# A change to a kernel

A Trainium2 kernel in raw Bass. Each change is traced through the code before it is run; then its result is given, and at the end why.

## The inputs

From the reference program:

~~~python
kernel_name = 'mk_cond_resid_d4_seqx_r4_29bfe0'
~~~

The reference program's inputs, by name, type and shape:

~~~text
x: float32 [64, 64, 256]
cond_1024: float32 [64, 256]
L0_cond_Wq: float32 [256, 256]
L0_cond_bq: float32 [256]
L0_cond_Wk_is: float32 [256, 256]
L0_cond_bk_is: float32 [256]
L0_cond_Wv_is: float32 [256, 256]
L0_cond_bv_is: float32 [256]
L0_cond_Wg: float32 [256, 1024]
L0_cond_bg: float32 [1024]
L0_cond_Wk_cs: float32 [256, 256]
L0_cond_bk_cs: float32 [256]
L0_cond_Wv_cs: float32 [256, 256]
L0_cond_bv_cs: float32 [256]
L0_cond_Wo_is: float32 [256, 256]
L0_cond_bo_is: float32 [256]
L0_cond_Wo_cs: float32 [256, 256]
L0_cond_bo_cs: float32 [256]
L0_cond_Wgate: float32 [512, 256]
L0_cond_bgate: float32 [256]
L0_cond_W1: float32 [256, 1024]
L0_cond_b1: float32 [1024]
L0_cond_W2: float32 [1024, 256]
L0_cond_b2: float32 [256]
L0_cond_ln1_g: float32 [256]
L0_cond_ln1_b: float32 [256]
L0_cond_ln2_g: float32 [256]
L0_cond_ln2_b: float32 [256]
L0_cond_Wout: float32 [256, 256]
L0_cond_bout: float32 [256]
L1_cond_Wx: float32 [256, 256]
L1_cond_Wh: float32 [256, 256]
L1_cond_b: float32 [256]
L2_cond_Wx: float32 [256, 1024]
L2_cond_Wh: float32 [256, 1024]
L2_cond_b: float32 [1024]
L3_cond_conv_b: float32 [256]
L3_cond_Wp: float32 [256, 128]
L3_cond_bp: float32 [128]
L3_cond_Ws: float32 [256, 64]
L3_cond_bs: float32 [64]
L3_cond_A_log: float32 [64]
L3_cond_dt_log: float32 [64]
L3_cond_Wo: float32 [64, 256]
L3_cond_bo: float32 [256]
~~~

## The kernel

This version passes the check below. Parts that the changes do not touch are left out, as marked.

~~~python
from contextlib import ExitStack
import concourse.bass as bass
from concourse import mybir
ALU = mybir.AluOpType
ACT = mybir.ActivationFunctionType
AX = mybir.AxisListType
F32 = mybir.dt.float32
BF16 = mybir.dt.bfloat16
P = 128
B, T, D = 64, 64, 256
H, DH, NK = 16, 16, 4
KT = D // P
HG = P // DH
CB = 8
CN = CB * T
NCH = B // CB
PAIRS = CB // 2
# ... lines 18 to 23 left out
def cond_resid_kernel(nc, a, out):
    ctx = ExitStack()
    with ctx:
        def sem(name):
            return ctx.enter_context(nc.semaphore(name))
        arena = ctx.enter_context(nc.sbuf_tensor("arena", [P, 52800], F32))
        psum = ctx.enter_context(nc.psum_tensor("psum", [P, 8, 512], F32))
        taken = [0]
        def carve(*dims):
            n = 1
            for d in dims:
                n *= d
            v = arena[:, taken[0]:taken[0] + n]
            taken[0] += n
            assert taken[0] <= 52800, taken[0]
            names = "abcd"[:len(dims)]
            if len(dims) == 1:
                return v
# ... lines 42 to 48 stand in the diff
        w_is = carve(KT, 2 * D)
        w_cs = carve(KT, 2 * D)
        w1 = carve(KT, FF)
# ... lines 52 to 59 left out
        kcsT = carve(KT, B, NK)
        kcs_bd = carve(KT, HG, CB * NK)
        vcs_rep = carve(PAIRS, D)
        vcs_bd = carve(PAIRS, D)
        v_bd = carve(CB, H // 2, 2, DH)
        e = carve(2 * 512)
        pT = carve(2 * PAIRS, P)
        contexts = carve(2 * KT, CN)
# ... lines 68 to 75 left out
        ffT = carve(KT, CN)
        hT = carve(FT, CN)
        xres = carve(KT, CN)
# ... lines 79 to 81 left out
        assert taken[0] <= overlay
        taken[0] = overlay
        zT, qT, kT = carve(KT, CN), carve(KT, CN), carve(KT, CN)
        k_bd = carve(KT, HG, CN)
# ... lines 86 to 91 left out
        condT = z_nat[:, 0, 0:KT * B].rearrange("p (k n) -> p k n", k=KT)
        gtT = z_nat[:, 1:3, :].rearrange("p a b -> p (a b)").rearrange("p (j k b) -> p j k b", j=NK, k=KT)
        vcs_nat = lnb[0:B]
        mask_f = x1_res[:, 1, 0:T]
        c_is, c_cs = cols[:, 32:34], cols[:, 34:36]
# ... lines 97 to 104 stand in the diff
        def col(name, k):
            c = COL[name] + k
            return cols[:, c:c + 1]
# ... lines 108 to 197 left out
        def count(value):
            return max(value, 0) if isinstance(value, int) else value
        def apart(eng):
            eng.sem_inc(passed, 1)
        def diag_rows(h):
            return slice(h * DH, (h + 1) * DH)
        kp = "(k p) n -> p k n"
        loads = []
        loads.append((wq, a["L0_cond_Wq"].rearrange(kp, p=P)))
        loads.append((wk, a["L0_cond_Wk_is"].rearrange(kp, p=P)))
        loads.append((wv, a["L0_cond_Wv_is"].rearrange(kp, p=P)))
        loads.append((zT, a["xT"].rearrange(kp, p=P)[:, :, 0:CN]))
        loads.append((cols[:, 0:NCOLS], a["cols0"]))
        first_loads, loads = loads, []
        loads.append((condT, a["condT"].rearrange(kp, p=P)))
        loads.append((wg, a["L0_cond_Wg"].rearrange(kp, p=P)))
        loads.append((bgc, a["bg_cols"]))
        loads.append((wvcs, a["L0_cond_Wv_cs"].rearrange(kp, p=P)))
        loads.append((wkcs, a["L0_cond_Wk_cs"].rearrange(kp, p=P)))
        loads.append((mask_f, a["mask"]))
        loads.append((hmask, a["hmask"]))
        loads.append((ident, a["ident"]))
        loads.append((vmask, a["vmask"]))
        cond_loads, loads = loads, []
        loads.append((w_is[:, :, 0:D], a["L0_cond_Wo_is"].rearrange(kp, p=P)))
        loads.append((w_cs[:, :, 0:D], a["L0_cond_Wo_cs"].rearrange(kp, p=P)))
        loads.append((wog_is, a["Wo_isT"].rearrange(kp, p=P)))
        loads.append((wog_cs, a["Wo_csT"].rearrange(kp, p=P)))
        loads.append((wgate, a["L0_cond_Wgate"].rearrange(kp, p=P)))
        gate_loads, loads = loads, []
        loads.append((w1, a["L0_cond_W1"].rearrange(kp, p=P)))
        loads.append((w2, a["L0_cond_W2"].rearrange(kp, p=P)))
        loads.append((wout, a["L0_cond_Wout"].rearrange(kp, p=P)))
        loads.append((ln1_g_row, a["L0_cond_ln1_g"].partition_broadcast(P)))
        loads.append((x1_b_row, a["L0_cond_ln1_b"].partition_broadcast(P)))
        loads.append((x1_res[:, 0, :], a["L0_cond_b2"].partition_broadcast(P)))
        loads.append((bias3[:, 2 * D:3 * D], a["L0_cond_bgate"].partition_broadcast(P)))
        LD_W = 16 * len(loads)
        LD_GATE = 16 * len(gate_loads)
# ... lines 237 to 255 stand in the diff
        cc, fc, ig, tc, h2n = carve(P), carve(P), carve(P), carve(P), carve(P)
        brow = carve(5 * D)
        bparts = carve(5 * D // 2).bitcast(BF16)
        bpart = carve(5 * D // 2).bitcast(BF16)
        ones = carve(B // 2).bitcast(BF16)
# ... lines 261 to 273 stand in the diff
        bpart_done = sem("bpart_done")
        brest_done = sem("brest_done")
# ... lines 276 to 288 left out
        tc_done = sem("tc_done")
        h2_done = sem("h2_done")
# ... lines 291 to 302 stand in the diff
        cvt_ps = sem("cvt_ps")
        cvt_done = sem("cvt_done")
# ... lines 305 to 311 left out
        v_done = sem("v_done")
        col3 = sem("col3")
# ... lines 314 to 330 stand in the diff
                step(t, t % 2)
            with eng.Fori(2, T // 2 - 1) as i:
# ... lines 333 to 338 left out
        def since(t, begin):
            return not isinstance(t, int) or t >= begin
        def sp_tail(sp):
            def load(landed, dst, src):
                sp.dma_start(dst, src).then_inc(landed, 16)
            sp.wait_ge(pv_ps, PAIRS * NCH)
            load(ld_bias, brow[:, 0:D], a["L1_cond_b"].partition_broadcast(P))
            load(ld_bias, brow[:, D:5 * D], a["L2_cond_b"].partition_broadcast(P))
            load(ld2, wx1, a["L1_cond_Wx"].rearrange(kp, p=P))
            load(ld2, wh1, a["L1_cond_Wh"].rearrange(kp, p=P))
            load(ld2, h1T, a["condT"].rearrange(kp, p=P))
            load(ld2, h2T, a["condT"].rearrange(kp, p=P))
            for k in range(KT):
# ... lines 352 to 394 stand in the diff
                return [psum[64 * h:64 * h + 64, bank, 0:n] for h in range(2)]
            def l1_x(t, r):
                pe.wait_ge(x1s_done, t + 1)
                pe.wait_ge(h1_done, count(t - 1))
                for h, o in enumerate(halves(r, P)):
                    mm(o, ones, bparts[:, h * P:(h + 1) * P], start=True, stop=False)
                for k in range(KT):
                    for h, o in enumerate(halves(r, P)):
                        mm(o, x1s[r][:, k, :], wx1[:, k, h * P:(h + 1) * P], start=False, stop=False)
            def l1_h(t, r):
                pe.wait_ge(h1t_done, t)
                for k in range(KT):
                    for h, o in enumerate(halves(r, P)):
                        x = mm(o, h1T[:, k, :], wh1[:, k, h * P:(h + 1) * P], start=False, stop=k == 1)
                x.then_inc(a1_ps, 1)
            def l2_part(r, k, src, w):
                for h in range(2):
                    x = mm(psum[64 * h:64 * h + 64, 2 + r, :], src[:, k, :], w[:, k, :, h * P:(h + 1) * P],
                           start=False, stop=w is wh2 and k == 1)
                return x
            def l2_bias(t, r):
                pe.wait_ge(x2_done, t + 1)
                pe.wait_ge(g_done, count(t - 1))
                bp = bparts[:, D:5 * D].rearrange("p (g n) -> p g n", g=4)
                for h in range(2):
                    mm(psum[64 * h:64 * h + 64, 2 + r, :], ones, bp[:, :, h * P:(h + 1) * P], start=True, stop=False)
# ... lines 421 to 424 left out
            def turn_h1(t):
# ... lines 426 to 428 left out
                pe.transpose(psum[:, 4, 0:P], h1n, ident).then_inc(h1t_ps, 1)
            def turn_h2(t):
                pe.wait_ge(h2_done, t + 1)
# ... lines 432 to 451 stand in the diff
                if before(t, T - 1):
                    turn_h1(t + 1)
                if before(t, T):
                    l2_part(r, 1, x2s[r], wx2)
                if since(t, 1):
# ... lines 457 to 462 stand in the diff
            l1_x(0, 0)
            l1_h(0, 0)
# ... lines 465 to 502 stand in the diff
                    n = 4 * j + g
                    h, i = g // 2, g % 2
                    pe.wait_ge(cvt_done, count(2 * (n - 1)))
                    for b in range(4):
                        q = h * 32 + j * CB + i * 4 + b
                        x = pe.transpose(psum[:, n % 2, b * P:(b + 1) * P], conv[:, :, q], ident)
# ... lines 509 to 511 left out
                if j > 1:
                    out_rows(4 * (j - 2) + 3)
# ... lines 514 to 520 stand in the diff
                            x = mm(psum[64 * h:64 * h + 64, 6 + w, :], wp[:, k, w * NS:(w + 1) * NS],
                                   cvT[h][:, k, :], start=k == 0, stop=k == 1)
# ... lines 523 to 525 left out
        def dve_tail(dve):
            tt = dve.tensor_tensor
            def cell(t):
# ... lines 529 to 531 left out
                tt(fc, ifo[:, 1, :], cc, ALU.mult).then_inc(fc_done, 1)
                dve.wait_ge(g_done, t + 1)
                tt(ig, ifo[:, 0, :], gg, ALU.mult).then_inc(ig_done, 1)
                dve.wait_ge(fc_done, t + 1)
                dve.wait_ge(ig_done, t + 1)
                tt(cc, fc, ig, ALU.add).then_inc(c_done, 1)
# ... lines 538 to 542 left out
            def layer1_out(t, r):
                dve.wait_ge(a2_ps, count(t - 1))
                dve.wait_ge(x3_done, count(t - 1))
                dve.wait_ge(x1s_done, t + 1)
                tt(x2s[r], h1T_ps, x1s[r], ALU.add).then_inc(x2_done, 1)
            def hidden(t, r):
                dve.wait_ge(tc_done, t + 1)
                dve.wait_ge(h2t_ps, t)
                tt(h2n, ifo[:, 2, :], tc, ALU.mult).then_inc(h2_done, 1)
                dve.wait_ge(h2t_ps, t + 1)
# ... lines 553 to 559 stand in the diff
            def step(t, r):
                if since(t, 1):
                    cell(t - 1)
                if before(t, T - 1):
                    copy_h1(t + 1)
                if since(t, 1):
# ... lines 566 to 575 stand in the diff
                                  ).then_inc(u_done, 1)
            dve.wait_ge(col3, 1)
            dve.scalar_tensor_tensor(out=cols3[:, 9:11], in0=cols3[:, 3:5], scalar=0.0, in1=cols3[:, 7:9],
                                     op0=ALU.max, op1=ALU.add).then_inc(col3, 1)
            dve.wait_ge(col3, 2)
            tt(cols3[:, 11:12], cols3[:, 9:10], cols3[:, 10:11], ALU.mult).then_inc(col3, 1)
            dve.wait_ge(col3, 3)
            dve.tensor_scalar(cols3[:, 12:13], cols3[:, 11:12], -1.0, 1.0, ALU.mult, ALU.add
                              ).then_inc(col3, 1)
            dve.wait_ge(u_ps, 4)
            dd = decay_data.rearrange("p (b t) -> p b t", t=T)
            dve.memset(dd, 1.0).then_inc(col3, 1)
            dve.wait_ge(col3, 5)
# ... lines 589 to 597 stand in the diff
                dve.wait_ge(ln_done, j + 1)
                dve.scalar_tensor_tensor(out=bt[:, r, :], in0=bt[:, r, :], scalar=0.0, in1=soft[:, r, :], op0=ALU.max,
                                         op1=ALU.add).then_inc(sp_done, 1)
            def drive(j):
                dve.wait_ge(sp_done, j + 1)
                dve.scalar_tensor_tensor(out=u[:, j, :], in0=u[:, j, :], scalar=cols3[:, 10:11], in1=bt[:, j % 2, :],
                                         op0=ALU.mult, op1=ALU.mult).then_inc(v_done, 1)
            def scan(j):
                dve.wait_ge(v_done, j + 1)
                dve.wait_ge(col3, 7)
                dve.wait_ge(yy_done, count(j - 1))
                dve.tensor_tensor_scan(st3[:, j % 2, :], decay_data, u[:, j, :], 0.0, ALU.mult, ALU.add
                                       ).then_inc(scan_done, 1)
            def read_out(j):
                dve.wait_ge(scan_done, j + 1)
# ... lines 613 to 663 stand in the diff
                a2 = psum[:, 2 + r, :].rearrange("p (g n) -> p g n", g=4)
                act.wait_ge(a2_ps, t + 1)
                act.wait_ge(h2_done, t)
                ac(ifo, a2[:, 0:3], ACT.Sigmoid).then_inc(ifo_done, 1)
                ac(gg, a2[:, 3], ACT.Tanh).then_inc(g_done, 1)
            def layer1(t, r):
                act.wait_ge(a1_ps, t + 1)
                act.wait_ge(h1t_ps, t)
                ac(h1n, psum[:, r, 0:P], ACT.Tanh).then_inc(h1_done, 1)
# ... lines 673 to 683 stand in the diff
                if before(t, T - 1):
# ... lines 685 to 707 stand in the diff
                act.wait_ge(sp_done, count(j - 1))
                log_part(soft[:, r, :], bt[:, r, :], j + 1).then_inc(ln_done, 1)
# ... lines 710 to 726 stand in the diff
                stage(t, t % 2)
            keep(0, 0)
            with pool.Fori(2, T // 2) as i:
                stage(2 * i, 0)
                keep(2 * i - 3, 1)
                stage(2 * i + 1, 1)
# ... lines 733 to 743 stand in the diff
            step(0, None, 1)
            step(1, 0, 2)
            with eng.Fori(2, NCH - 1) as c:
# ... lines 747 to 750 left out
        def _(sp):
            def load(landed, dst, src):
                sp.dma_start(dst, src).then_inc(landed, 16)
            def load_zt(n):
                sp.wait_ge(v_ps, 2 * n)
                apart(sp)
                load(ld_zt, zT, a["xT"].rearrange(kp, p=P)[:, :, bass.ds(n * CN, CN)])
            def load_vcs(c):
                apart(sp)
                src = vcs_dram.rearrange("j (i s) n -> s j i n", s=2)[:, :, bass.ds(c * PAIRS, PAIRS), :]
                for half in range(2):
                    for j in range(NK):
                        sp.dma_start(vcs_rep[64 * half + j:64 * half + 64:NK],
                                     src[half, j].unsqueeze(0).broadcast_to([H, PAIRS, D])).then_inc(ld_vcs, 16)
            def spread_k(c):
                sp.wait_ge(zero_done, 1)
                apart(sp)
                sp.wait_ge(kt_done, KT * (c + 1))
                apart(sp)
                sp.wait_ge(scores_ps, PAIRS * c)
                for h in range(HG):
                    sp.dma_start(k_bd[diag_rows(h), :, h, :], kT[diag_rows(h)]).then_inc(ld_kbd, 16)
            for dst, dram in first_loads:
                load(ld_first, dst, dram)
            for dst, dram in cond_loads:
                load(ld_cond, dst, dram)
            spread_k(0)
            for dst, dram in gate_loads:
                load(ld_gate, dst, dram)
            sp.wait_ge(vcs_done, NK)
            sp.dma_start(vcs_dram.rearrange("j b n -> b j n"), vcs_nat).then_inc(st_vcs, 16)
            sp.wait_ge(st_vcs, 16)
            load_vcs(0)
            load_zt(1)
            for dst, dram in loads:
                load(ld_w, dst, dram)
            def step(c, q, n):
                if n is not None and since(n, 2):
                    load_zt(n)
                if q is not None:
                    sp.wait_ge(iz_done, PAIRS * q)
                    apart(sp)
                    load(ld_zn, z_nat, a["x_nat"].rearrange("(c i p) n -> c p i n", i=PAIRS, p=P)[q])
                    sp.wait_ge(xout_done, KT * q)
                    apart(sp)
                    load(ld_xr, xres, a["xT"].rearrange(kp, p=P)[:, :, bass.ds(q * CN, CN)])
                if n is not None:
                    sp.wait_ge(vcsbd_done, n)
# ... lines 799 to 803 left out
        def _(pe):
            mm = pe.matmul
# ... lines 806 to 839 left out
            def bias_rows():
# ... lines 841 to 843 left out
                for i, c_ in enumerate((c_is, c_cs)):
                    for k in range(KT):
                        x = mm(psum[:, 7, i * D + k * P:i * D + (k + 1) * P], c_[:, k:k + 1].broadcast_to([P, P]),
                               ident, start=True, stop=True)
# ... lines 848 to 903 left out
            def transposes(c, p):
# ... lines 905 to 910 left out
                pe.transpose(cspT_ps, cs_e.rearrange("p a b -> p (a b)"), ident).then_inc(pt_ps, 1)
# ... lines 912 to 929 left out
            def project(q, i, nq):
# ... lines 931 to 937 left out
                if i >= 2:
                    pe.wait_ge(abias_done, count(PAIRS * q + i - 1))
                bank = 4 + 2 * (i % 2)
# ... lines 941 to 957 left out
            def ff_up(q, i):
# ... lines 959 to 963 left out
                if i >= 4:
                    pe.wait_ge(gelu_done, count(FT * q + i - 3))
# ... lines 966 to 1059 left out
        def layer_norm(dve, q, ks):
# ... lines 1061 to 1066 left out
            dve.tensor_scalar(ve, mv[:, :, 1], EPS, None, ALU.add).then_inc(ves, 1)
# ... lines 1068 to 1072 left out
        def _(dve):
            tt, ts = dve.tensor_tensor, dve.tensor_scalar
            def setup():
                dve.wait_ge(ld_cond, LD_COND)
                dve.tensor_copy(mask_l[:], ident[:, 0:T]).then_inc(mask_done, 1)
                dve.tensor_copy(mask_r[:], mask_f).then_inc(mask_done, 1)
                dve.wait_ge(gt_ps, 1)
                tt(gtT.rearrange("p j k b -> p (j k) b"), psum[:, 6, :].rearrange("p (a b) -> p a b", b=B),
                   bgc.unsqueeze(2).broadcast_to([P, NK * KT, B]), ALU.add).then_inc(gt_done, 1)
# ... lines 1082 to 1086 left out
                for g in range(KT):
                    ts(kcsT[:, g].rearrange("p b j -> p j b"),
                       psum[:, 7, g * 256:(g + 1) * 256].rearrange("p (j b) -> p j b", b=B),
                       col("bk_cs", g), None, ALU.add).then_inc(kcs_done, 1)
            def gate_weights():
# ... lines 1092 to 1096 left out
                tt(c_is, psum[:, 6, 0:2], cols[:, COL["bo_is"]:COL["bo_is"] + 2], ALU.add).then_inc(cst_done, 1)
                tt(c_cs, psum[:, 6, 2:4], cols[:, COL["bo_cs"]:COL["bo_cs"] + 2], ALU.add).then_inc(cst_done, 1)
            def bias_rows():
                dve.wait_ge(ld_w, LD_W)
                tt(x1_b_row, x1_b_row, x1_res[:, 0, :], ALU.add).then_inc(half_done, 1)
# ... lines 1102 to 1106 left out
            def qkv(n):
                dve.wait_ge(scores_ps, PAIRS * n)
                for g in range(KT):
                    dve.wait_ge(kq_ps, 4 * n + 3 + g)
                    ts(qT[:, g, :], psum[:, 6 + g, :], col("bq", g), None, ALU.add).then_inc(qt_done, 1)
# ... lines 1112 to 1124 left out
            def shift(c, p):
                u = PAIRS * c + p + 1
                dve.wait_ge(nmax_done, u)
                dve.wait_ge(pt_ps, count(u - 1))
                tt(e3, s3, nmax.unsqueeze(2).broadcast_to([P, H, T]), ALU.subtract).then_inc(sub_done, 1)
                dve.wait_ge(csmax_done, u)
                tt(cs_e, cs3, csm.unsqueeze(2).broadcast_to([P, H, NK]), ALU.subtract).then_inc(cssub_done, 1)
            def sums(c, p):
                u = PAIRS * c + p + 1
                dve.wait_ge(exp_done, u)
                dve.tensor_reduce(rsum, e3, AX.X, ALU.add).then_inc(rsum_done, 1)
                dve.wait_ge(csexp_done, u)
                dve.tensor_reduce(css, cs_e, AX.X, ALU.add).then_inc(cssum_done, 1)
# ... lines 1138 to 1140 left out
                tt(e3, e3, rinv.unsqueeze(2).broadcast_to([P, H, T]), ALU.mult).then_inc(p_done, 1)
# ... lines 1142 to 1144 left out
                tt(cs_e, cs_e, css.unsqueeze(2).broadcast_to([P, H, NK]), ALU.mult).then_inc(csp_done, 1)
# ... lines 1146 to 1149 left out
            def add_bias(q, i):
                dve.wait_ge(a_ps, PAIRS * q + i + 1)
                dve.wait_ge(f_done, count(PAIRS * q + i - 1))
                banks = psum[:, 4 + 2 * (i % 2):6 + 2 * (i % 2), :].rearrange("p a n -> p (a n)")
                tt(proj3[:, i % 2], banks[:, 0:3 * D], bias3, ALU.add).then_inc(abias_done, 1)
            def fuse(q, i):
# ... lines 1156 to 1159 left out
                dve.scalar_tensor_tensor(out=x3[:, 1], in0=x3[:, 2], scalar=1.0, in1=x3[:, 1], op0=ALU.add,
# ... lines 1161 to 1165 left out
                dve.scalar_tensor_tensor(out=lnb[:, i, :], in0=x3[:, 1], scalar=0.5, in1=x3[:, 0], op0=ALU.mult,
                                         op1=ALU.add).then_inc(f_done, 1)
            def copy_xT(q, turned, bank, dst, g, b, copied):
                for k in range(KT):
                    dve.wait_ge(turned, KT * q + k + 1)
                    ts(dst[:, k, :], psum[:, bank + k, :], col(g, k), col(b, k), ALU.mult, ALU.add
                       ).then_inc(copied, 1)
            def add_ff(q, i):
# ... lines 1174 to 1177 left out
                tt(lnb[:, i, :], psum[:, 4 + i, 0:D], x1_res[:, i, :], ALU.add).then_inc(y_done, 1)
            def residual(q):
                dve.wait_ge(ld_xr, 16 * (q + 1))
# ... lines 1181 to 1187 stand in the diff
            def split_biases():
                dve.wait_ge(ld_bias, 32)
                dve.wait_ge(bones, 3)
                for i in range(3):
                    row = slice(32 * i, 32 * i + 1)
                    dve.wait_ge(brest_done, i)
                    dve.tensor_copy(bparts[row], brow[row]).then_inc(bpart_done, 1)
                    if i < 2:
                        dve.tensor_copy(bpart, brow).then_inc(bpart_done, 1)
                        dve.wait_ge(bpart_done, 2 * i + 2)
                        tt(brow, brow, bpart, ALU.subtract).then_inc(brest_done, 1)
            def step(c, q, n):
                for p in range(PAIRS):
# ... lines 1201 to 1209 left out
                    if p == 1 and q is not None and since(q, 1):
# ... lines 1211 to 1267 left out
        def _(act):
            ac = act.activation
            def keys(n):
                act.wait_ge(ld_kbd, 16 * HG * n)
                for g in range(KT):
                    act.wait_ge(kq_ps, 4 * n + g + 1)
                    ac(kT[:, g, :], psum[:, 4 + g, :], ACT.Identity, bias=col("bk_is", g)).then_inc(kt_done, 1)
            def values(n):
                act.wait_ge(pv_ps, PAIRS * n)
                act.wait_ge(v_ps, 2 * n + 1)
                for half in range(2):
                    for h2 in range(2):
                        dst, src = values_of(0, half, h2)
                        ac(dst, src, ACT.Copy).then_inc(v0_done, 1)
            def exps(c, p):
                u = PAIRS * c + p + 1
                act.wait_ge(sub_done, u)
                ac(e, e, ACT.Exp, scale=SCALE).then_inc(exp_done, 1)
                act.wait_ge(cssub_done, u)
                ac(cs_e, cs_e, ACT.Exp, scale=SCALE).then_inc(csexp_done, 1)
            def copies(c, p):
                u = PAIRS * c + p + 1
                act.wait_ge(pt_ps, u)
                act.wait_ge(pv_ps, count(u - 1))
                ac(pT[:, 4:8, :], pT_ps[:, 4:8, :], ACT.Copy).then_inc(pt1_done, 1)
                if p == 0 and isinstance(c, int) and c == 0:
                    act.wait_ge(zero_done, 2)
                for half in range(2):
                    d = slice(half * 64, half * 64 + 64)
                    ac(cs_pT[d, d], cspT_ps[:, d], ACT.Copy).then_inc(cspt_done, 1)
            def copy_contexts(c, p):
# ... lines 1299 to 1301 left out
                ac(contexts[:, :, p * P:(p + 1) * P], contexts_ps, ACT.Copy).then_inc(ctx_done, 1)
            def gate(q, i):
                act.wait_ge(abias_done, PAIRS * q + i + 1)
                g = proj3[:, i % 2, 2 * D:3 * D]
                ac(g, g, ACT.Tanh, scale=0.5).then_inc(th_done, 1)
# ... lines 1307 to 1353 left out
        def _(pool):
            tt = pool.tensor_tensor
# ... lines 1356 to 1379 left out
            def mix(q, i):
# ... lines 1381 to 1383 left out
                tt(x3[:, 1], x3[:, 1], x3[:, 0], ALU.subtract).then_inc(dd_done, 1)
# ... lines 1385 to 1387 left out
                tt(x3[:, 0], x3[:, 0], z_nat[:, i, :], ALU.add).then_inc(iz_done, 1)
            def tail(q, p):
                if p == 0:
# ... lines 1391 to 1393 left out
                    tt(rstd, ve, neg_half, ALU.pow).then_inc(rstd1, 1)
# ... lines 1395 to 1404 left out
                if p == 3:
                    pool.wait_ge(ve2, q + 1)
                    tt(rstd, ve, neg_half, ALU.pow).then_inc(rstd2, 1)
# ... lines 1408 to 1454 left out
~~~

## The check

Each version is built for the chip and then run in the instruction-level simulator with its race detector on. The run must end, and the outputs must be finite and agree with the reference within bounds. A version can fail by a data race, a semaphore race, a deadlock, NaN or inf, wrong values, a read of memory that it has not written, or a refusal by the build. The simulator fills memory that was never written with NaN and refuses most reads of bytes that still belong to an earlier tile.

## Change 1, to the kernel above

~~~diff
--- before.py
+++ after.py
@@ -42,7 +42,7 @@
             return v.rearrange(f"p ({' '.join(names)}) -> p {' '.join(names)}",
                                **{n: d for n, d in zip(names, dims)})
         ident = carve(P)
-        xT_all = carve(KT, T, B)
+        xT_all = carve(KT, B, T)
         phase_start = taken[0]
         overlay = phase_start + (T + B) * D
         wq, wk, wv = carve(KT, D), carve(KT, D), carve(KT, D)
@@ -97,8 +97,7 @@
         mask_l = ctx.enter_context(nc.sbuf_tensor("mask_l", [P, T], BF16))
         mask_r = ctx.enter_context(nc.sbuf_tensor("mask_r", [P, T], BF16))
         vcs_dram = nc.dram_tensor("vcs_dram", (NK, B, D), F32, kind="Internal").ap()
-        x3_dram = nc.dram_tensor("x3_dram", (T, B, D), F32, kind="Internal").ap()
-        x3r_dram = nc.dram_tensor("x3r_dram", (T, B, D), F32, kind="Internal").ap()
+        taps_dram = nc.dram_tensor("taps_dram", (D, P), F32, kind="Internal").ap()
         COL = {name: 2 * i for i, name in enumerate(COLS0)}
         NCOLS = 2 * (len(COLS0) - 1) + FT
         bgc = proj3[:, 0, 0:8]
@@ -237,19 +236,23 @@
         LD_FIRST = 16 * len(first_loads)
         LD_COND = 16 * len(cond_loads)
         taken[0] = phase_start
-        toeplitz = carve(T, D)
-        x3r = carve(B, D)
-        assert taken[0] == overlay
+        toeplitz = carve(P, T)
+        x3r = carve(P, B)
+        cp_rows, cp_cols = carve(D), carve(KT, P)
+        decay_data = carve(CN)
+        cvT = carve(KT, CN), carve(KT, CN)
+        bt, ct, soft, st3, y3 = (carve(2, CN) for _ in range(5))
+        out_rows_sb = carve(16, 2, D)
+        assert taken[0] <= overlay
+        taken[0] = overlay
         ws, wp, wo3 = carve(KT, NS), carve(KT, 2 * NS), carve(D)
-        cols3 = carve(16)
+        cols3 = carve(18)
         buffers = taken[0]
         wx1, wh1 = carve(KT, D), carve(KT, D)
         wx2, wh2 = carve(KT, 4, D), carve(KT, 4, D)
         x1s = [carve(KT, B), carve(KT, B)]
         x2s = [carve(KT, B), carve(KT, B)]
-        x3pair = carve(KT, 2, B)
-        x3s = [x3pair[:, :, r, :] for r in range(2)]
-        x3n = carve(D)
+        x3s = [carve(KT, B), carve(KT, B)]
         h1T, h2T = carve(KT, B), carve(KT, B)
         h1n = carve(P)
         ifo, gg = carve(3, P), carve(P)
@@ -261,13 +264,6 @@
         taken[0] = buffers
         conv = carve(P, B)
         u = carve(4, CN)
-        taken[0] = P
-        decay_data = carve(CN)
-        cvT = carve(KT, CN), carve(KT, CN)
-        bt, ct, soft, st3, y3 = (carve(2, CN) for _ in range(5))
-        taken[0] = phase_start + T * D
-        x3t = carve(B // 2, D)
-        bo_row = carve(D)
         ld2 = sem("ld2")
         ld_toe = sem("ld_toe")
         bones = sem("bones")
@@ -291,12 +287,12 @@
         h2t_ps = sem("h2t_ps")
         h2t_done = sem("h2t_done")
         x3_done = sem("x3_done")
-        x3_ps = sem("x3_ps")
-        x3n_done = sem("x3n_done")
+        ld_cp = sem("ld_cp")
+        cp_ps = sem("cp_ps")
+        cp_done = sem("cp_done")
+        st_cp = sem("st_cp")
         x3all_done = sem("x3all_done")
         ld3 = sem("ld3")
-        ld_x3r = sem("ld_x3r")
-        ld_x3t = sem("ld_x3t")
         u_ps = sem("u_ps")
         u_done = sem("u_done")
         conv_ps = sem("conv_ps")
@@ -314,17 +310,13 @@
         scan_done = sem("scan_done")
         yy_done = sem("yy_done")
         yo_ps = sem("yo_ps")
-        xb_done = sem("xb_done")
-        o_done = sem("o_done")
+        bo_done = sem("bo_done")
+        o_done = [sem(f"o_done_{r}") for r in range(2)]
         st_out = sem("st_out")
-        st_x3 = sem("st_x3")
-        st_x3r = sem("st_x3r")
+        st_x3r = [sem(f"st_x3r_{r}") for r in range(2)]
         conv_done = [sem(f"conv_done_{r}") for r in range(2)]
         LD2 = 16 * 8
-        LATE = 3 * T // 4
-        def tiles(g):
-            j, h = g // 2, g % 2
-            return slice(16 * h + 4 * j, 16 * h + 4 * j + 4)
+        LD3 = 16 * 11
         STEPS = T
         def wave(eng, step):
             for t in range(4):
@@ -352,43 +344,37 @@
                 load(ld2, wx2[:, k], a["L2_cond_Wx"].rearrange("(k p) (g n) -> k p g n", p=P, n=D)[k])
                 load(ld2, wh2[:, k], a["L2_cond_Wh"].rearrange("(k p) (g n) -> k p g n", p=P, n=D)[k])
             load(ld3, ws, a["L3_cond_Ws"].rearrange(kp, p=P))
-            load(ld3, wp, a["L3_cond_Wp"].rearrange(kp, p=P))
+            for r in range(2):
+                load(ld3, wp[64 * r:64 * r + 64],
+                     a["L3_cond_Wp"].rearrange("(r c p) n -> r p c n", r=2, p=64)[r])
             for h in range(2):
                 load(ld3, wo3[64 * h:64 * h + 64], a["L3_cond_Wo"])
-            load(ld3, cols3[:, 0:7], a["cols3"])
+            load(ld3, cols3[:, 0:5], a["cols3"][:, 0:5])
+            for r in range(2):
+                for c in range(2):
+                    sp.dma_start(cols3[64 * r:64 * r + 64, 5 + c:6 + c], a["cols3"][64 * c:64 * c + 64, 5 + r:6 + r],
+                                 allow_slow_non_contiguous=True).then_inc(ld3, 16)
+            sp.dma_start(cols3[:, 13:15], a["L3_cond_bo"].rearrange("(k p) -> p k", p=P),
+                         allow_slow_non_contiguous=True).then_inc(ld3, 16)
             sp.wait_ge(xout_done, KT * NCH)
-            cp = a["cond_pad"]
-            load(ld_toe, toeplitz[0:T].rearrange("p t d -> p (t d)"),
-                 bass.AP(cp.tensor, D, [[D, T], [1, T * D]]))
-            def store(t):
-                sp.wait_ge(x3n_done, t + 1)
-                apart(sp)
-                sp.dma_start(x3_dram[bass.ds(t - 1, 2)].rearrange("o b n -> (o b) n"), x3n).then_inc(st_x3, 16)
-                for r in range(2):
-                    sp.dma_start(x3r_dram[bass.ds(T - t - r, 1)].rearrange("o b n -> (o b) n"),
-                                 x3n[B * r:B * (r + 1)]).then_inc(st_x3r, 16)
-            store(1)
-            with sp.Fori(1, LATE // 2) as i:
-                store(2 * i + 1)
-            sp.wait_ge(st_x3r, 16 * LATE)
-            load(ld_x3r, x3r[T - LATE:T], x3r_dram[T - LATE:T])
-            with sp.Fori(LATE // 2, T // 2) as i:
-                store(2 * i + 1)
-            sp.wait_ge(st_x3, 8 * T)
-            sp.wait_ge(st_x3r, 16 * T)
-            load(ld_x3r, x3r[0:T - LATE], x3r_dram[0:T - LATE])
-            sp.wait_ge(conv_ps, 16)
-            x3_tiles = x3_dram.rearrange("t (i s) n -> s t i n", s=2)
-            load(ld_x3t, bo_row, a["L3_cond_bo"].partition_broadcast(P))
-            for g in range(8):
-                for h in range(2):
-                    load(ld_x3t, x3t[T * h:T * h + T, 4 * g:4 * g + 4, :], x3_tiles[h][:, tiles(g), :])
-            out_tiles = out.rearrange("(i h) t n -> (h t) i n", h=2)
-            for g in range(8):
-                sp.wait_ge(o_done, 2 * (g + 1))
-                sp.dma_start(out_tiles[:, tiles(g), :], x3t[:, 4 * g:4 * g + 4, :]
-                             ).then_inc(st_out, 16)
-            sp.wait_ge(st_out, 16 * 8)
+            load(ld_cp, cp_rows, a["cond_pad"])
+            sp.wait_ge(cp_done, 1)
+            sp.dma_start(taps_dram.rearrange("(k p) j -> p k j", p=P), cp_cols).then_inc(st_cp, 16)
+            sp.wait_ge(st_cp, 16)
+            for r in range(2):
+                load(ld_toe, toeplitz[64 * r:64 * r + 64],
+                     bass.AP(taps_dram.tensor, r * P * P + 1, [[1, T], [P, P], [1, T]]))
+            for t in range(T):
+                sp.wait_ge(x3_done, t + 1)
+                for k in range(KT):
+                    row = 64 * k + T - 1 - t
+                    sp.dma_start(x3r[row:row + 1], x3s[t % 2][:, k, :]).then_inc(st_x3r[t % 2], 16)
+            out_tiles = out.rearrange("b t n -> (b t) n").rearrange("(m q p) n -> m p q n", q=2, p=P)
+            for m in range(16):
+                j, h, i = m // 4, m // 2 % 2, m % 2
+                sp.wait_ge(o_done[m % 2], m // 2 + 1)
+                sp.dma_start(out_tiles[8 * h + 2 * j + i], out_rows_sb[:, m]).then_inc(st_out, 16)
+            sp.wait_ge(st_out, 16 * 16)
         def pe_tail(pe):
             mm = pe.matmul
             def halves(bank, n):
@@ -432,20 +418,11 @@
                 pe.wait_ge(h2t_done, t)
                 pe.wait_ge(x3_done, t)
                 pe.transpose(psum[:, 5, 0:P], h2n, ident).then_inc(h2t_ps, 1)
-            def turn_x3(t):
-                pe.wait_ge(x3_done, t + 1)
-                pe.wait_ge(x3n_done, t - 1)
-                apart(pe)
-                for k in range(KT):
-                    x = pe.transpose(psum[:, 6, k * P:(k + 1) * P], x3pair[:, k].rearrange("p r b -> p (r b)"), ident)
-                x.then_inc(x3_ps, 2)
             def step(t, r):
                 if since(t, 1):
                     l2_h(t - 1, 1 - r)
                 if before(t, T - 1):
                     l1_h(t + 1, 1 - r)
-                if since(t, 2) and r == 1:
-                    turn_x3(t - 2)
                 if before(t, T):
                     l2_bias(t, r)
                     l2_part(r, 0, x2s[r], wx2)
@@ -457,6 +434,10 @@
                     turn_h2(t - 1)
                 if before(t, T - 2):
                     l1_x(t + 2, r)
+            pe.wait_ge(ld_cp, 16)
+            for k in range(KT):
+                x = pe.transpose(psum[:, 6, k * P:(k + 1) * P], cp_rows[:, k * P:(k + 1) * P], ident)
+            x.then_inc(cp_ps, 1)
             pe.wait_ge(ld2, LD2)
             pe.wait_ge(bones, 3)
             pe.wait_ge(bpart_done, 5)
@@ -465,38 +446,49 @@
             l1_x(1, 1)
             turn_h1(0)
             wave(pe, step)
-            turn_x3(T - 1)
-            pe.wait_ge(ld3, 16 * 5)
+            pe.wait_ge(ld3, LD3)
             pe.wait_ge(x3all_done, T)
             for j in range(4):
                 pe.wait_ge(u_done, count(j - 1))
                 for k in range(KT):
                     for h in range(2):
-                        rhs = xT_all[:, k, :, h * 32 + j * CB:h * 32 + (j + 1) * CB].rearrange("p t b -> p b t")
+                        rhs = xT_all[:, k, h * 32 + j * CB:h * 32 + (j + 1) * CB, :]
                         x = mm(psum[64 * h:64 * h + 64, j % 2, :], ws[:, k, :], rhs, start=k == 0, stop=k == 1)
                 x.then_inc(u_ps, 1)
-            pe.wait_ge(ld_toe, 16)
-            pe.wait_ge(ld_x3r, 32)
-            for i in range(P // 8):
-                pe.wait_ge(conv_done[i % 2], count((i - 4) // 2 + 1))
+            pe.wait_ge(ld_toe, 32)
+            pe.wait_ge(st_x3r[0], 16 * T)
+            pe.wait_ge(st_x3r[1], 16 * T)
+            for i in range(8):
+                for r in range(2):
+                    pe.wait_ge(conv_done[r], count(i - 1))
                 for j in range(8):
-                    for h in range(2):
-                        d = h * P + 8 * i + j
-                        x = mm(psum[64 * h:64 * h + 64, 2 + i % 4, j * B:(j + 1) * B], toeplitz[0:T, :, d],
-                               x3r[0:T, :, d], start=True, stop=True)
+                    for r in range(2):
+                        for c in range(2):
+                            d = 64 * c + 8 * i + j
+                            x = mm(psum[64 * c:64 * c + 64, 2 + 2 * (i % 2) + r, j * B:(j + 1) * B],
+                                   toeplitz[64 * r:64 * r + 64, d, :], x3r[64 * r:64 * r + 64, d, :],
+                                   start=True, stop=True)
                 x.then_inc(conv_ps, 1)
             pe.wait_ge(u_done, 4)
             pe.wait_ge(conv_done[0], 8)
             pe.wait_ge(conv_done[1], 8)
+            pe.wait_ge(bo_done, KT)
             def out_rows(m):
                 j, h, i = m // 4, m // 2 % 2, m % 2
+                bank = 2 + m % 4
+                pe.wait_ge(o_done[m % 2], count(m // 2 - 1))
+                for q in range(2):
+                    b0 = h * 32 + j * CB + 4 * i + 2 * q
+                    for k in range(KT):
+                        mm(psum[:, bank, q * D + k * P:q * D + (k + 1) * P],
+                           xT_all[:, k, b0:b0 + 2, :].rearrange("p b t -> p (b t)"), ident,
+                           start=q + k == 0, stop=False, is_transpose=True, skip_group_check=True)
                 pe.wait_ge(yy_done, j + 1)
-                pe.wait_ge(o_done, count(m - 3))
                 for q in range(2):
                     t = 2 * i + q
-                    x = mm(psum[:, 2 + m % 4, q * D:(q + 1) * D],
+                    x = mm(psum[:, bank, q * D:(q + 1) * D],
                            y3[64 * h:64 * h + 64, j % 2, t * P:(t + 1) * P], wo3[64 * h:64 * h + 64, :],
-                           start=True, stop=True)
+                           start=False, stop=q == 1, skip_group_check=True)
                 x.then_inc(yo_ps, 1)
             for j in range(4):
                 for g in range(4):
@@ -514,7 +506,6 @@
                 pe.wait_ge(cvt_done, 8 * (j + 1))
                 pe.wait_ge(b_done, j)
                 pe.wait_ge(ct_done, j)
-                pe.wait_ge(x3n_done, T)
                 for w in range(2):
                     for k in range(KT):
                         for h in range(2):
@@ -553,7 +544,7 @@
                 hT_ps = psum[:, 5, 0:P].rearrange("p (k b) -> p k b", k=KT)
                 dve.wait_ge(h2t_done, t)
                 dve.tensor_copy(h2T, hT_ps).then_inc(h2t_done, 1)
-                dve.wait_ge(x3_ps, t - r)
+                dve.wait_ge(st_x3r[r], 16 * (t - r))
                 dve.wait_ge(x3all_done, count(t - 1))
                 dve.wait_ge(x2_done, t + 1)
                 tt(x3s[r], hT_ps, x2s[r], ALU.add).then_inc(x3_done, 1)
@@ -566,10 +557,12 @@
                     hidden(t - 1, 1 - r)
                 if before(t, T - 1):
                     layer1_out(t + 1, 1 - r)
+            dve.wait_ge(cp_ps, 1)
+            dve.tensor_copy(cp_cols, psum[:, 6, 0:D].rearrange("p (k j) -> p k j", k=KT)).then_inc(cp_done, 1)
             copy_h1(0)
             layer1_out(0, 0)
             wave(dve, step)
-            dve.wait_ge(ld3, 16 * 5)
+            dve.wait_ge(ld3, LD3)
             for j in range(4):
                 dve.wait_ge(u_ps, j + 1)
                 dve.tensor_scalar(u[:, j, :], psum[:, j % 2, :], cols3[:, 0:1], None, ALU.add
@@ -589,9 +582,10 @@
             dve.memset(dd[:, :, 0:1], 0.0).then_inc(col3, 1)
             dve.wait_ge(col3, 6)
             dve.tensor_scalar(dd, dd, cols3[:, 12:13], None, ALU.mult).then_inc(col3, 1)
-            for i in range(0, P // 8, 2):
+            for i in range(8):
                 dve.wait_ge(conv_ps, i + 1)
-                dve.tensor_copy(conv[:, 8 * i:8 * i + 8, :], psum[:, 2 + i % 4, :].rearrange("p (d b) -> p d b", b=B)
+                dve.tensor_copy(conv[:, 8 * i:8 * i + 8, :],
+                                psum[:, 2 + 2 * (i % 2), :].rearrange("p (d b) -> p d b", b=B)
                                 ).then_inc(conv_done[0], 1)
             def softplus(j):
                 r = j % 2
@@ -613,51 +607,46 @@
                 dve.wait_ge(ct_done, j + 1)
                 dve.wait_ge(yo_ps, count(4 * (j - 1)))
                 tt(y3[:, j % 2, :], st3[:, j % 2, :], ct[:, j % 2, :], ALU.mult).then_inc(yy_done, 1)
-            def out_add(m):
-                dve.wait_ge(xb_done, m // 4 + 1)
+            def out_copy(m):
                 dve.wait_ge(yo_ps, m + 1)
-                rows = x3t[:, 2 * m:2 * m + 2, :].rearrange("p a n -> p (a n)")
-                tt(rows, psum[:, 2 + m % 4, :], rows, ALU.add).then_inc(o_done, 1)
+                dve.tensor_copy(out_rows_sb[:, m].rearrange("p q n -> p (q n)"), psum[:, 2 + m % 4, :]
+                                ).then_inc(o_done[0], 1)
             def copy_conv(j, g):
                 n = 4 * j + g
                 conv_t = psum[:, n % 2, :].rearrange("p (b k t) -> p b k t", k=KT, t=T)
                 dve.wait_ge(cvt_ps, n + 1)
                 dve.wait_ge(bc_ps, j)
-                for k in range(KT):
-                    dve.tensor_scalar(
-                        cvT[g // 2][:, k, g % 2 * 256:(g % 2 + 1) * 256].rearrange("p (b t) -> p b t", t=T),
-                        conv_t[:, :, k, :], cols3[:, 5 + k:6 + k], None, ALU.add).then_inc(cvt_done, 1)
+                dve.tensor_scalar(
+                    cvT[g // 2][:, 0, g % 2 * 256:(g % 2 + 1) * 256].rearrange("p (b t) -> p b t", t=T),
+                    conv_t[:, :, 0, :], cols3[:, 5:6], None, ALU.add).then_inc(cvt_done, 1)
+                dve.tensor_scalar(
+                    cvT[g // 2][:, 1, g % 2 * 256:(g % 2 + 1) * 256].rearrange("p (b t) -> p b t", t=T),
+                    conv_t[:, :, 1, :], cols3[:, 6:7], None, ALU.add).then_inc(cvt_done, 1)
             for j in range(4):
                 copy_conv(j, 0)
                 copy_conv(j, 1)
-                if j > 1:
-                    out_add(4 * (j - 2))
                 copy_conv(j, 2)
                 if j > 1:
-                    out_add(4 * (j - 2) + 1)
+                    out_copy(4 * (j - 2))
                 copy_conv(j, 3)
                 if j:
                     softplus(j - 1)
                     drive(j - 1)
-                if j > 1:
-                    out_add(4 * (j - 2) + 2)
-                if j:
                     scan(j - 1)
                     read_out(j - 1)
                 if j > 1:
-                    out_add(4 * (j - 2) + 3)
+                    out_copy(4 * (j - 2) + 2)
                 dve.wait_ge(bc_ps, j + 1)
                 dve.wait_ge(v_done, count(j - 1))
                 dve.tensor_scalar(bt[:, j % 2, :], psum[:, 6, :], cols3[:, 1:2], None, ALU.add
                                   ).then_inc(b_done, 1)
-            for m in (8, 9, 10):
-                out_add(m)
+            out_copy(8)
             softplus(3)
             drive(3)
             scan(3)
             read_out(3)
-            for m in range(11, 16):
-                out_add(m)
+            for m in (10, 12, 14):
+                out_copy(m)
         def act_tail(act):
             ac = act.activation
             def gates(t, r):
@@ -673,11 +662,6 @@
             def cell_tanh(t):
                 act.wait_ge(c_done, t + 1)
                 ac(tc, cc, ACT.Tanh).then_inc(tc_done, 1)
-            def rows(t):
-                act.wait_ge(x3_ps, t + 1)
-                act.wait_ge(st_x3, 8 * (t - 1))
-                act.wait_ge(st_x3r, 16 * (t - 1))
-                ac(x3n, psum[:, 6, 0:D], ACT.Copy).then_inc(x3n_done, 2)
             def step(t, r):
                 if since(t, 1):
                     gates(t - 1, 1 - r)
@@ -685,23 +669,30 @@
                     layer1(t + 1, 1 - r)
                 if since(t, 1):
                     cell_tanh(t - 1)
-                if since(t, 2) and r == 1:
-                    rows(t - 2)
             layer1(0, 0)
             wave(act, step)
-            rows(T - 1)
             def log_part(dst, src, n0):
                 ac(dst, src, ACT.Abs).then_inc(abs_done, 1)
                 act.wait_ge(abs_done, n0 + 1)
                 ac(dst, dst, ACT.Exp, scale=-1.0).then_inc(ex_done, 1)
                 act.wait_ge(ex_done, n0 + 1)
                 return ac(dst, dst, ACT.Ln, bias=1.0)
-            act.wait_ge(ld3, 16 * 5)
+            act.wait_ge(ld3, LD3)
             log_part(cols3[:, 7:9], cols3[:, 3:5], 0).then_inc(col3, 1)
-            for i in range(1, P // 8, 2):
+            act.wait_ge(u_ps, 4)
+            for i in range(8):
+                if i == 1:
+                    for k in range(KT):
+                        x = xT_all[:, k].rearrange("p b t -> p (b t)")
+                        ac(x, x, ACT.Identity, bias=cols3[:, 13 + k:14 + k]).then_inc(bo_done, 1)
                 act.wait_ge(conv_ps, i + 1)
-                ac(conv[:, 8 * i:8 * i + 8, :], psum[:, 2 + i % 4, :].rearrange("p (d b) -> p d b", b=B), ACT.Copy
+                ac(conv[:, 64 + 8 * i:64 + 8 * i + 8, :],
+                   psum[:, 3 + 2 * (i % 2), :].rearrange("p (d b) -> p d b", b=B), ACT.Copy
                    ).then_inc(conv_done[1], 1)
+            def out_copy(m):
+                act.wait_ge(yo_ps, m + 1)
+                ac(out_rows_sb[:, m].rearrange("p q n -> p (q n)"), psum[:, 2 + m % 4, :], ACT.Copy
+                   ).then_inc(o_done[1], 1)
             for j in range(4):
                 r = j % 2
                 act.wait_ge(b_done, j + 1)
@@ -710,17 +701,22 @@
                 act.wait_ge(bc_ps, j + 1)
                 act.wait_ge(yy_done, count(j - 1))
                 ac(ct[:, r, :], psum[:, 7, :], ACT.Tanh, bias=cols3[:, 2:3]).then_inc(ct_done, 1)
+                if j:
+                    out_copy(4 * (j - 1) + 1)
+                    out_copy(4 * (j - 1) + 3)
+            out_copy(13)
+            out_copy(15)
         def pool_tail(pool):
             def stage(t, r):
                 pool.wait_ge(x2_done, count(t - 1))
                 pool.wait_ge(a1_ps, count(t - 1))
                 apart(pool)
-                pool.tensor_copy(x1s[r], xT_all[:, :, bass.ds(t, 1), :].rearrange("p k o b -> p k (o b)")
+                pool.tensor_copy(x1s[r], xT_all[:, :, :, bass.ds(t, 1)].rearrange("p k b o -> p k (b o)")
                                  ).then_inc(x1s_done, 1)
             def keep(t, r):
                 pool.wait_ge(x3_done, t + 1)
                 apart(pool)
-                pool.tensor_copy(xT_all[:, :, bass.ds(t, 1), :].rearrange("p k o b -> p k (o b)"), x3s[r]
+                pool.tensor_copy(xT_all[:, :, :, bass.ds(t, 1)].rearrange("p k b o -> p k (b o)"), x3s[r]
                                  ).then_inc(x3all_done, 1)
             pool.wait_ge(xout_done, KT * NCH)
             for t in range(4):
@@ -733,11 +729,6 @@
                 keep(2 * i - 2, 0)
             for t in range(T - 3, T):
                 keep(t, t % 2)
-            for q in range(4):
-                pool.wait_ge(ld_x3t, 16 * 17)
-                pool.tensor_tensor(x3t[:, 8 * q:8 * q + 8, :], x3t[:, 8 * q:8 * q + 8, :],
-                                   bo_row.unsqueeze(1).broadcast_to([P, 8, D]), ALU.add
-                                   ).then_inc(xb_done, 1)
         block = ctx.enter_context(nc.Block())
         def pipeline(eng, first, step):
             first()
@@ -1181,7 +1172,7 @@
                 for m in range(KT):
                     dve.wait_ge(wout_ps, KT * q + m + 1)
                     dve.scalar_tensor_tensor(
-                        out=xT_all[:, m, :, bass.ds(q * CB, CB)].rearrange("p t b -> p b t"),
+                        out=xT_all[:, m, bass.ds(q * CB, CB), :],
                         in0=psum[:, 6 + m, :].rearrange("p (b t) -> p b t", t=T), scalar=col("bout", m),
                         in1=xres[:, m, :].rearrange("p (b t) -> p b t", t=T), op0=ALU.add,
                         op1=ALU.add).then_inc(xout_done, 1)
~~~

### Trace

1. Hunks in order.
- `xT_all` becomes `(KT, B, T)`; same 8192 words.
- `x3_dram`/`x3r_dram` give way to `taps_dram` (256,128).
- The phase area is carved anew: `toeplitz(P,T)`, `x3r(P,B)`, `cp_rows`, `cp_cols`, `decay_data`, `cvT`, five pairs, `out_rows_sb`. `cols3` grows to 18; `x3pair`/`x3n` become two `x3s`.
- Semaphores: `ld_cp, cp_ps, cp_done, st_cp, bo_done`, lists `o_done`, `st_x3r`; `LD3 = 16 * 11`.
- SP: permuted `wp` and `cols3` loads, taps through DRAM, 64 unrolled row stores, 16 output stores.
- PE: `turn_x3` goes, `cp_rows` transposes are added (bank 6), conv is split by `r`, and `out_rows` adds the residual by transposes.
- DVE/ACT: `cp_cols`, conv copies, `bo`, `out_copy`. Pool: strided `stage`/`keep`; the `bo_row` add goes. `residual` writes the new layout.

2. Space. Words from `phase_start`: 8192+8192 = 16384, `cp_rows` 256, `cp_cols` 256 gives 16896, `decay_data` 512 gives 17408, `cvT` 2048 gives 19456, five of 1024 give 24576, `out_rows_sb` 16*2*256 = 8192 gives 32768. `overlay` is `(T + B) * D` = 32768, so `assert taken[0] <= overlay` holds exactly. Above it: ws 128, wp 256, wo3 256, cols3 18 = 658; conv 8192 and u 2048 reach 10898, inside the 11264 of zT, qT, kT, k_bd.

3. Does the early load of `cp_rows` overwrite a live main-phase buffer? SP first runs `sp.wait_ge(xout_done, KT * NCH)`, the last residual. That follows the last `wout_ps`, and every printed stage feeds that chain. The tenants' carves at 16384 are partly left out, so only the printed chain supports this. PE writes bank 6 after `pe.wait_ge(ld_cp, 16)`, hence after the DVE residual read bank 6. DVE reads it on `cp_ps`, SP stores on `cp_done`, and `sp.wait_ge(st_cp, 16)` precedes the DRAM read. The cycle SP, PE, DVE, SP is a chain: no party waits on a later one.

4. Tap indices. `cp_cols[p,k,j]` = cond_pad[j, 128k+p], stored at row 128k+p. `bass.AP(taps_dram.tensor, r * P * P + 1, [[1, T], [P, P], [1, T]])` gives toeplitz[s,d,t] = pad[1+s+t] of channel 128r+d. The old pattern gave row 1+s+t as well. The largest element is 16384+1+63+127*128+63 = 32767, the last one. In bounds.

5. Row stores. `row = 64 * k + T - 1 - t`: t=0 goes to rows 63 and 127, t=63 to 0 and 64. So s = 63-t, as in the old reversed order. The destination `x3r[row:row+1]` is [1,128,64] and the source [128,64]: same 8192 elements in the same order, differing by a leading unit dimension. Whether the builder minds that is not shown; nothing printed makes it a fault.

6. Can DVE overwrite `x3s[r]` before its two stores land? `dve.wait_ge(st_x3r[r], 16 * (t - r))`: t=2 needs 32, both stores of t=0; t=33 needs 512, which is 16 earlier odd steps times 32; t=63 needs 992 = 31*32. Each wait is the full sum of everything issued on that semaphore, because SP stores t only after `x3_done` t+1. The Trainium skill's DMA page warns that two transfers sharing a semaphore can meet a partial count early; here only complete totals are waited for. PE waits 16*64 = 1024 on each: 32 steps times 32. Pool's read is covered by `x3all_done` t-1.

7. Conv permutation. Out partitions are 64c+t, bank 2+2*(i%2)+r, and channel is 128r+64c+8i+j. DVE copies r=0 to columns 8i.., ACT r=1 to 64+8i... The transposes put 64r+jj on partitions and (b,c,t) on columns. `wp` is loaded as `"(r c p) n -> r p c n"`, the same channel. `cols3[64r.., 5+c]` takes source [64c.., 5+r], channel 128r+64c+p. They agree.

8. Conv banks. Different row tiles (r) use different banks, the condition the skill's PSUM page sets for two TensorE row tiles. DVE reads bank 2 or 4, ACT 3 or 5. Reuse at i=2 needs `conv_done[r]` 1, at i=7 needs 6. `conv` overlays `x3s` and weights, but `conv_ps` follows `st_x3r` and `x3all_done`; `u` overlays `bparts`, whose readers precede `u_ps` on PE.

9. `LD3`: ws 1, wp 2, wo3 2, cols 1+4, bo 1 = 11. Toeplitz gives 32 and PE waits 32. `cols3` indices reach 14 of 18.

10. Residual. ACT adds bo in place after `act.wait_ge(u_ps, 4)`, so PE's reads of `xT_all` and Pool's `keep` are over. PE waits `bo_done` KT. Each bank: the first transpose has start at q=k=0, three more without, then two matmuls without start. Could a matmul overwrite the transpose? The skill's PSUM page says an fp32 transpose sets its bits; only narrow-element ones failed to. The start clears the bank before any of the group's columns are written, so later transposes overwrite and matmuls add. Closed by `start=q + k == 0`.

11. Output index. b0 = 32h+8j+4i+2q; y3 columns (2i+q)*128 start at local batch 4i+2q; store block 8h+2j+i starts at batch 32h+8j+4i. All agree.

12. Does the new ACT `out_copy` deadlock? The PE lines that place most `out_rows` are left out; m=3 is shown in trip j=2. ACT trip 1 writes ct(1), then waits yo_ps 2 and 4. PE trip 2 needs yy_done 1, produced in DVE trip 1 from ct(0), and its bc needs ct_done 2, already given. DVE trip 2 needs ln_done 2, issued before the ACT wait. In trip 3, m=5 needs `o_done[1]` 1 and m=6 needs `o_done[0]` 2, both from the previous trip. At the tail m=12 needs `o_done[0]` 5 (m=8, before `softplus(3)`), m=15 needs `o_done[1]` 6 (m=11). DVE issues evens in order, ACT odds. m-4 is the previous user of each bank, and m//2-1 counts it. No cycle appears.

13. Pool: `stage` and `keep` now step 64 elements in the free dimension, same partitions and engine; column t is read by `stage(t)` before `keep(t)` writes it. Legal for SBUF.

14. Removed waits: `x3_ps`, `x3n_done`, `st_x3`, `xb_done` lose all their printed uses along with their buffers; bank 6 needs no `x3n_done` guard since only the early taps used it.

15. The riskiest access is the overwrite of `x3s` under in-flight row stores, closed by `16 * (t - r)` on separate parity semaphores; next is accumulation onto transposes, closed by the bits. Left-out carves and the unit-dimension DMA remain minor doubts. The forecast is a pass.

Verdict before the run: it passes the check (chance of passing: 77 in 100).

### Result

The version passed the check. It also gave the right result on a Trainium2 chip.

## Why change 1 passed

A near version failed with a semaphore race:

~~~text
SemaphoreRace: DVE (I-4060) waits for semaphore $232 st_x3r >= 32, which can be met by SP (I-302) (incremented it to 16), SP (I-303) (incremented it to 32) and also by SP (I-305) (incremented it to 48), SP (I-306) (incremented it to 64): on hardware the wait may pass after either.
~~~

From that version to this one:

~~~diff
--- before.py
+++ after.py
@@ -314,5 +314,5 @@
         o_done = [sem(f"o_done_{r}") for r in range(2)]
         st_out = sem("st_out")
-        st_x3r = sem("st_x3r")
+        st_x3r = [sem(f"st_x3r_{r}") for r in range(2)]
         conv_done = [sem(f"conv_done_{r}") for r in range(2)]
         LD2 = 16 * 8
@@ -369,5 +369,5 @@
                 for k in range(KT):
                     row = 64 * k + T - 1 - t
-                    sp.dma_start(x3r[row:row + 1], x3s[t % 2][:, k, :]).then_inc(st_x3r, 16)
+                    sp.dma_start(x3r[row:row + 1], x3s[t % 2][:, k, :]).then_inc(st_x3r[t % 2], 16)
             out_tiles = out.rearrange("b t n -> (b t) n").rearrange("(m q p) n -> m p q n", q=2, p=P)
             for m in range(16):
@@ -457,5 +457,6 @@
                 x.then_inc(u_ps, 1)
             pe.wait_ge(ld_toe, 32)
-            pe.wait_ge(st_x3r, 32 * T)
+            pe.wait_ge(st_x3r[0], 16 * T)
+            pe.wait_ge(st_x3r[1], 16 * T)
             for i in range(8):
                 for r in range(2):
@@ -544,5 +545,5 @@
                 dve.wait_ge(h2t_done, t)
                 dve.tensor_copy(h2T, hT_ps).then_inc(h2t_done, 1)
-                dve.wait_ge(st_x3r, count(32 * (t - 1)))
+                dve.wait_ge(st_x3r[r], 16 * (t - r))
                 dve.wait_ge(x3all_done, count(t - 1))
                 dve.wait_ge(x2_done, t + 1)
~~~

The easiest place to break was the reuse of `x3s[r]` while SP's row stores from it are still in flight. `tt(x3s[r], hT_ps, x2s[r], ALU.add)` at step t overwrites the tile that two stores of step t-2 read.

The near version put every store on one `st_x3r`. DVE I-4060 waited for 32, which is `count(32 * (t - 1))` at t = 2. The message lists SP I-302 and I-303 (to 16 and 32) and also I-305 and I-306 (to 48 and 64). By the code these are likely the stores of t = 0 and of t = 1. Both pairs may be in flight, so 32 need not mean that t = 0 has finished.

This version uses `.then_inc(st_x3r[t % 2], 16)` and `dve.wait_ge(st_x3r[r], 16 * (t - r))`. At t = 2 the wait is 32 on the even semaphore. SP issues the t = 2 stores only after `sp.wait_ge(x3_done, t + 1)`, and DVE gives that increment after this wait. Only the two t = 0 stores can then have raised it, and 32 is their full total.

The message gives the checker's rule. The Trainium skill's DMA page gives the chip's reason: two DMAs in flight on one semaphore can fill a count together. PE's final waits of 1024 each are full totals too.

The trace in hindsight. The forecast was right. Step 6 decided it, and its 32, 512, 992 and 1024 recount.

False details, none of which carries the verdict:
- Step 1, "64 unrolled row stores": 64 steps times KT = 2 make 128.
- Step 12, "both from the previous trip": `o_done[1]` 1 for m = 5 comes from `out_copy(1)` in ACT trip j = 1; only `o_done[0]` 2 comes from DVE trip 2.
- Step 14, "only the early taps used it": the `6 + w` matmuls also write bank 6, as does the main phase.

Steps 3 and 12 leaned on left-out carves and PE lines. The passing run settles the doubts about the unit dimension and left-out carves for this build. The reported right result on a chip is separate evidence.

To carry over. When a change adds DMA stores from alternating tiles, check that each reuse wait counts every increment on its semaphore that is ordered neither after the wait nor after the increments it counts; one semaphore per tile parity did that here.
